# Start-up overlap around the second layer norm: scratch placement of its inverse deviation, order of the first rotary work on the vector and scalar engines, and the order of weight loads on the sync queue

A Trainium2 kernel in raw Bass, reviewed for correctness before it was run.

## The reference

~~~python
import numpy as np
import jax
import jax.numpy as jnp
def _softmax(x, axis=-1):
    return jax.nn.softmax(x, axis=axis)
def _gelu(x):
    return jax.nn.gelu(x, approximate=True)
def _silu(x):
    return jax.nn.silu(x)
def _sigmoid(x):
    return jax.nn.sigmoid(x)
def _layernorm(x, axis=-1, eps=1e-05):
    m = jnp.mean(x, axis=axis, keepdims=True)
    v = jnp.var(x, axis=axis, keepdims=True)
    return (x - m) / jnp.sqrt(v + eps)
def _scatter_add(tgt, idx, src, axis=0):
    return tgt.at[idx].add(src)
def _segment_sum(src, seg, n):
    return jax.ops.segment_sum(src, seg, n)
kernel_name = 'mk_adaln_d1_jaxref_r8_ec1303'
def setup_inputs(seed: int=0):
    np.random.seed(seed)
    _w = jnp.asarray
    def _L0_attn_setup():
        import jax, jax.numpy as jnp
        import numpy as np
        import math
        N_HEAD = 8
        def _rope(x):
            D = x.shape[-1]
            S = x.shape[-2]
            inv_freq = 1.0 / 10000.0 ** (jnp.arange(0, D, 2, dtype=jnp.float32) / D)
            t = jnp.arange(S, dtype=jnp.float32)
            freqs = jnp.repeat(t[:, None] * inv_freq[None, :], 2, axis=-1)
            cos = jnp.cos(freqs).astype(x.dtype)
            sin = jnp.sin(freqs).astype(x.dtype)
            xp = x.reshape(*x.shape[:-1], D // 2, 2)
            rot = jnp.stack((-xp[..., 1], xp[..., 0]), axis=-1).reshape(x.shape)
            return x * cos + rot * sin
        def _row_linear(x, Wo):
            B, S, P = x.shape
            E = Wo.shape[0]
            x = jnp.swapaxes(x, 1, 2).reshape(B, S, P)
            x = jnp.einsum('bsp,ep->bse', x, Wo)
            x = x.reshape(B, E, -1)
            return jnp.swapaxes(x, 1, 2)
        key = jax.random.key(seed)
        k0, k1, k2, k3, k4 = jax.random.split(key, 5)
        B, S, E, P = (4, 256, 128, 128)
        std = 1.0 / math.sqrt(E)
        return {'emb': jax.random.normal(k0, (B, S, E), dtype=jnp.float32), 'W1': jax.random.normal(k1, (P, E), dtype=jnp.float32) * std, 'W2': jax.random.normal(k2, (P, E), dtype=jnp.float32) * std, 'W3': jax.random.normal(k3, (P, E), dtype=jnp.float32) * std, 'Wo': jax.random.normal(k4, (E, P), dtype=jnp.float32) * std}
    _L0_attn_in = _L0_attn_setup()
    def _L0_ffn_setup():
        import jax, jax.numpy as jnp
        import numpy as np
        DIM = 128
        DEPTH = 6
        HEADS = 16
        DIM_HEAD = 64
        WINDOW = 32
        INNER = HEADS * DIM_HEAD
        DIM_INNER = int(DIM * 4 * 2 / 3)
        QK_SCALE = 8.0
        def shift_tokens(t):
            a, s = jnp.split(t, 2, -1)
            s = jnp.pad(s, ((0, 0), (1, 0), (0, 0)))[:, :-1]
            return jnp.concatenate([a, s], -1)
        def l2norm(t):
            return t / jnp.maximum(jnp.linalg.norm(t, axis=-1, keepdims=True), 1e-12)
        def rotate_half(x):
            x1, x2 = jnp.split(x, 2, -1)
            return jnp.concatenate([-x2, x1], -1)
        def rotary_tables(n):
            half = jnp.arange(0, DIM_HEAD, 2, dtype=jnp.float32)
            inv_freq = 1.0 / 10000.0 ** (half / DIM_HEAD)
            t = jnp.arange(n, dtype=jnp.float32)
            freqs = t[:, None] * inv_freq[None, :]
            freqs = jnp.concatenate([freqs, freqs], -1)
            base_scale = (half + 0.4 * DIM_HEAD) / (1.4 * DIM_HEAD)
            power = (t - n // 2) / (WINDOW // 2)
            scale = base_scale[None, :] ** power[:, None]
            scale = jnp.concatenate([scale, scale], -1)
            return (freqs, scale)
        def local_attention(q, k, v):
            b, h, n, d = q.shape
            w = WINDOW
            nw = n // w
            bq = q.reshape(b, h, nw, w, d)
            bk = k.reshape(b, h, nw, w, d)
            bv = v.reshape(b, h, nw, w, d)
            def look(t):
                p = jnp.pad(t, ((0, 0), (0, 0), (1, 0), (0, 0), (0, 0)))
                return jnp.concatenate([p[:, :, :nw], p[:, :, 1:]], axis=3)
            bk2, bv2 = (look(bk), look(bv))
            seq = jnp.arange(n).reshape(nw, w)
            seq_p = jnp.pad(seq, ((1, 0), (0, 0)), constant_values=-1)
            jt = jnp.concatenate([seq_p[:nw], seq_p[1:]], axis=1)
            it = seq[:, :, None]
            jb = jt[:, None, :]
            mask = (it < jb) | (it > jb + w) | (jb == -1)
            sim = jnp.einsum('bhwie,bhwje->bhwij', bq, bk2) * QK_SCALE
            sim = jnp.where(mask, -jnp.finfo(sim.dtype).max, sim)
            attn = jax.nn.softmax(sim, -1)
            out = jnp.einsum('bhwij,bhwje->bhwie', attn, bv2)
            return out.reshape(b, h, n, d)
        def attn_layer(x, Wqkv, qs, ksc, Wo):
            b, n, _ = x.shape
            qkv = x @ Wqkv
            q, k, v = jnp.split(qkv, 3, -1)
            sh = lambda t: t.reshape(b, n, HEADS, DIM_HEAD).transpose(0, 2, 1, 3)
            q, k, v = (sh(q), sh(k), sh(v))
            q = l2norm(q) * qs
            k = l2norm(k) * ksc
            freqs, scale = rotary_tables(n)
            cos, sin = (jnp.cos(freqs), jnp.sin(freqs))
            q = q * cos * scale + rotate_half(q) * sin * scale
            inv = 1.0 / scale
            k = k * cos * inv + rotate_half(k) * sin * inv
            out = local_attention(q, k, v)
            out = out.transpose(0, 2, 1, 3).reshape(b, n, INNER)
            return out @ Wo
        def ffn_layer(x, g, bln, W1, b1, W2, b2):
            mu = x.mean(-1, keepdims=True)
            var = ((x - mu) ** 2).mean(-1, keepdims=True)
            xn = (x - mu) / jnp.sqrt(var + 1e-05) * g + bln
            hg = xn @ W1 + b1
            a, gate = jnp.split(hg, 2, -1)
            return a * jax.nn.gelu(gate, approximate=False) @ W2 + b2
        key = jax.random.key(seed)
        ks = jax.random.split(key, 8)
        B, N = (2, 256)
        init = lambda k, shape: jax.random.normal(k, shape, jnp.float32) * 0.02
        return {'x': jax.random.normal(ks[0], (B, N, DIM), jnp.float32), 'Wqkv': init(ks[1], (DEPTH, DIM, 3 * INNER)), 'q_scale': jnp.ones((DEPTH, DIM_HEAD), jnp.float32), 'k_scale': jnp.ones((DEPTH, DIM_HEAD), jnp.float32), 'Wo': init(ks[2], (DEPTH, INNER, DIM)), 'ln_g': jnp.ones((DEPTH, DIM), jnp.float32), 'ln_b': jnp.zeros((DEPTH, DIM), jnp.float32), 'W1': init(ks[3], (DEPTH, DIM, 2 * DIM_INNER)), 'b1': jnp.zeros((DEPTH, 2 * DIM_INNER), jnp.float32), 'W2': init(ks[4], (DEPTH, DIM_INNER, DIM)), 'b2': jnp.zeros((DEPTH, DIM), jnp.float32)}
    _L0_ffn_in = _L0_ffn_setup()
    _L0_c = _w((lambda *s: np.random.randn(*s).astype(np.float32) * 0.05)(8, 128))
    _L0_wmod = _w((lambda *s: np.random.randn(*s).astype(np.float32) * 0.05)(128, 6 * 128) * 128 ** (-0.5))
    _d = {'L0_attn_emb': _L0_attn_in['emb'], 'L0_attn_W1': _L0_attn_in['W1'], 'L0_attn_W2': _L0_attn_in['W2'], 'L0_attn_W3': _L0_attn_in['W3'], 'L0_attn_Wo': _L0_attn_in['Wo'], 'L0_ffn_Wqkv': _L0_ffn_in['Wqkv'], 'L0_ffn_q_scale': _L0_ffn_in['q_scale'], 'L0_ffn_k_scale': _L0_ffn_in['k_scale'], 'L0_ffn_Wo': _L0_ffn_in['Wo'], 'L0_ffn_ln_g': _L0_ffn_in['ln_g'], 'L0_ffn_ln_b': _L0_ffn_in['ln_b'], 'L0_ffn_W1': _L0_ffn_in['W1'], 'L0_ffn_b1': _L0_ffn_in['b1'], 'L0_ffn_W2': _L0_ffn_in['W2'], 'L0_ffn_b2': _L0_ffn_in['b2'], 'L0_c': _L0_c, 'L0_wmod': _L0_wmod}
    _x0 = _d['L0_attn_emb']
    _d['L0_attn_emb'] = jax.random.normal(jax.random.fold_in(jax.random.key(seed), 1), (8, 256, 128), dtype=_x0.dtype)
    del _x0
    return _d
def reference(L0_attn_emb, L0_attn_W1, L0_attn_W2, L0_attn_W3, L0_attn_Wo, L0_ffn_Wqkv, L0_ffn_q_scale, L0_ffn_k_scale, L0_ffn_Wo, L0_ffn_ln_g, L0_ffn_ln_b, L0_ffn_W1, L0_ffn_b1, L0_ffn_W2, L0_ffn_b2, L0_c, L0_wmod):
    def _L0_attn_ref(emb, W1, W2, W3, Wo):
        import jax, jax.numpy as jnp
        import numpy as np
        import math
        N_HEAD = 8
        def _rope(x):
            D = x.shape[-1]
            S = x.shape[-2]
            inv_freq = 1.0 / 10000.0 ** (jnp.arange(0, D, 2, dtype=jnp.float32) / D)
            t = jnp.arange(S, dtype=jnp.float32)
            freqs = jnp.repeat(t[:, None] * inv_freq[None, :], 2, axis=-1)
            cos = jnp.cos(freqs).astype(x.dtype)
            sin = jnp.sin(freqs).astype(x.dtype)
            xp = x.reshape(*x.shape[:-1], D // 2, 2)
            rot = jnp.stack((-xp[..., 1], xp[..., 0]), axis=-1).reshape(x.shape)
            return x * cos + rot * sin
        def _row_linear(x, Wo):
            B, S, P = x.shape
            E = Wo.shape[0]
            x = jnp.swapaxes(x, 1, 2).reshape(B, S, P)
            x = jnp.einsum('bsp,ep->bse', x, Wo)
            x = x.reshape(B, E, -1)
            return jnp.swapaxes(x, 1, 2)
        B, S, E = emb.shape
        P = W1.shape[0]
        H = N_HEAD
        D = P // H
        q = jnp.einsum('bse,pe->bsp', emb, W1).reshape(B, H, S, D)
        k = jnp.einsum('bse,pe->bsp', emb, W2).reshape(B, H, S, D)
        v = jnp.einsum('bse,pe->bsp', emb, W3).reshape(B, H, S, D)
        q = _rope(q)
        k = _rope(k)
        scores = jnp.einsum('bhqd,bhkd->bhqk', q, k).astype(jnp.float32) / math.sqrt(H)
        attn = jax.nn.softmax(scores, axis=-1).astype(v.dtype)
        out = jnp.einsum('bhqk,bhkd->bhqd', attn, v)
        out = jnp.swapaxes(out, 1, 2).reshape(B, S, P)
        return _row_linear(out, Wo)
    def _L0_ffn_ref(x, Wqkv, q_scale, k_scale, Wo, ln_g, ln_b, W1, b1, W2, b2):
        import jax, jax.numpy as jnp
        import numpy as np
        DIM = 128
        DEPTH = 6
        HEADS = 16
        DIM_HEAD = 64
        WINDOW = 32
        INNER = HEADS * DIM_HEAD
        DIM_INNER = int(DIM * 4 * 2 / 3)
        QK_SCALE = 8.0
        def shift_tokens(t):
            a, s = jnp.split(t, 2, -1)
            s = jnp.pad(s, ((0, 0), (1, 0), (0, 0)))[:, :-1]
            return jnp.concatenate([a, s], -1)
        def l2norm(t):
            return t / jnp.maximum(jnp.linalg.norm(t, axis=-1, keepdims=True), 1e-12)
        def rotate_half(x):
            x1, x2 = jnp.split(x, 2, -1)
            return jnp.concatenate([-x2, x1], -1)
        def rotary_tables(n):
            half = jnp.arange(0, DIM_HEAD, 2, dtype=jnp.float32)
            inv_freq = 1.0 / 10000.0 ** (half / DIM_HEAD)
            t = jnp.arange(n, dtype=jnp.float32)
            freqs = t[:, None] * inv_freq[None, :]
            freqs = jnp.concatenate([freqs, freqs], -1)
            base_scale = (half + 0.4 * DIM_HEAD) / (1.4 * DIM_HEAD)
            power = (t - n // 2) / (WINDOW // 2)
            scale = base_scale[None, :] ** power[:, None]
            scale = jnp.concatenate([scale, scale], -1)
            return (freqs, scale)
        def local_attention(q, k, v):
            b, h, n, d = q.shape
            w = WINDOW
            nw = n // w
            bq = q.reshape(b, h, nw, w, d)
            bk = k.reshape(b, h, nw, w, d)
            bv = v.reshape(b, h, nw, w, d)
            def look(t):
                p = jnp.pad(t, ((0, 0), (0, 0), (1, 0), (0, 0), (0, 0)))
                return jnp.concatenate([p[:, :, :nw], p[:, :, 1:]], axis=3)
            bk2, bv2 = (look(bk), look(bv))
            seq = jnp.arange(n).reshape(nw, w)
            seq_p = jnp.pad(seq, ((1, 0), (0, 0)), constant_values=-1)
            jt = jnp.concatenate([seq_p[:nw], seq_p[1:]], axis=1)
            it = seq[:, :, None]
            jb = jt[:, None, :]
            mask = (it < jb) | (it > jb + w) | (jb == -1)
            sim = jnp.einsum('bhwie,bhwje->bhwij', bq, bk2) * QK_SCALE
            sim = jnp.where(mask, -jnp.finfo(sim.dtype).max, sim)
            attn = jax.nn.softmax(sim, -1)
            out = jnp.einsum('bhwij,bhwje->bhwie', attn, bv2)
            return out.reshape(b, h, n, d)
        def attn_layer(x, Wqkv, qs, ksc, Wo):
            b, n, _ = x.shape
            qkv = x @ Wqkv
            q, k, v = jnp.split(qkv, 3, -1)
            sh = lambda t: t.reshape(b, n, HEADS, DIM_HEAD).transpose(0, 2, 1, 3)
            q, k, v = (sh(q), sh(k), sh(v))
            q = l2norm(q) * qs
            k = l2norm(k) * ksc
            freqs, scale = rotary_tables(n)
            cos, sin = (jnp.cos(freqs), jnp.sin(freqs))
            q = q * cos * scale + rotate_half(q) * sin * scale
            inv = 1.0 / scale
            k = k * cos * inv + rotate_half(k) * sin * inv
            out = local_attention(q, k, v)
            out = out.transpose(0, 2, 1, 3).reshape(b, n, INNER)
            return out @ Wo
        def ffn_layer(x, g, bln, W1, b1, W2, b2):
            mu = x.mean(-1, keepdims=True)
            var = ((x - mu) ** 2).mean(-1, keepdims=True)
            xn = (x - mu) / jnp.sqrt(var + 1e-05) * g + bln
            hg = xn @ W1 + b1
            a, gate = jnp.split(hg, 2, -1)
            return a * jax.nn.gelu(gate, approximate=False) @ W2 + b2
        for i in range(DEPTH):
            x = attn_layer(shift_tokens(x), Wqkv[i], q_scale[i], k_scale[i], Wo[i]) + x
            x = ffn_layer(shift_tokens(x), ln_g[i], ln_b[i], W1[i], b1[i], W2[i], b2[i]) + x
        return x
    x = L0_attn_emb
    mod = (_silu(L0_c) @ L0_wmod).reshape(L0_c.shape[0], 6, 1, -1)
    sa, ca, ga, sb, cb, gb = (mod[:, 0], mod[:, 1], mod[:, 2], mod[:, 3], mod[:, 4], mod[:, 5])
    ga = (2 * (ga >= 0) - 1) * jnp.maximum(jnp.abs(ga), 0.25)
    gb = (2 * (gb >= 0) - 1) * jnp.maximum(jnp.abs(gb), 0.25)
    h = _layernorm(x, axis=-1) * (1 + ca) + sa
    x = x + ga * _L0_attn_ref(h, L0_attn_W1, L0_attn_W2, L0_attn_W3, L0_attn_Wo)
    h = _layernorm(x, axis=-1) * (1 + cb) + sb
    x = x + gb * _L0_ffn_ref(h, L0_ffn_Wqkv, L0_ffn_q_scale, L0_ffn_k_scale, L0_ffn_Wo, L0_ffn_ln_g, L0_ffn_ln_b, L0_ffn_W1, L0_ffn_b1, L0_ffn_W2, L0_ffn_b2)
    return x
_drawn_inputs = setup_inputs
def setup_inputs(seed=0):
    import zlib
    import numpy as np
    out = dict(_drawn_inputs(seed))
    spreads = {'L0_ffn_q_scale': (1.0, 0.6),
     'L0_ffn_k_scale': (1.0, 0.6),
     'L0_ffn_ln_g': (1.0, 0.6),
     'L0_ffn_ln_b': (0.0, 0.8),
     'L0_ffn_b1': (0.0, 0.8),
     'L0_ffn_b2': (0.0, 0.655)}
    factors = {'L0_ffn_W1': 7.423, 'L0_ffn_W2': 7.286}
    for name, (base, spread) in spreads.items():
        noise = np.random.default_rng([zlib.crc32(name.encode()), seed]).standard_normal(out[name].shape)
        drawn = base * np.exp(spread * noise) if base else spread * noise
        out[name] = jnp.asarray(drawn.astype(out[name].dtype))
    for name, factor in factors.items():
        out[name] = (out[name] * factor).astype(out[name].dtype)
    return out
~~~

## The kernel before

This version passed the check below.

Parts that the change does not touch are left out, as marked.

~~~python
from contextlib import ExitStack
import concourse.bass as bass
from concourse import mybir
ACT = mybir.ActivationFunctionType
ALU = mybir.AluOpType
AX = mybir.AxisListType
F32 = mybir.dt.float32
BF16 = mybir.dt.bfloat16
F32R = mybir.dt.float32r
P = 128
B, N, E = 8, 256, 128
T = B * N
DEPTH = 6
AH, AD = 8, 16
AG = E // AD
AW = 32
AT = N // AH
H, D = 16, 64
INNER = H * D
W = 32
SPAN = 64
U = N // P
HC = H // 2
VD = D + 1
ON = 66
VW = (H // 2) * (D + 1) + 8
HID = 341
HT = [(0, 128), (128, 128), (256, HID - 256)]
SLOTS = DEPTH * B
LAG = 3
CH = 512
NC = T // CH
HP = N + 1
NEG = -1e30
CREDIT = 8
LAST_BANKS = {SLOTS - 3: (7, 6, 1), SLOTS - 2: (4, 5, 2), SLOTS - 1: (7, 6, 1)}
C_ID, C_MEAN, C_SUM2, C_MASK = 0, 128, 256, 384
C_ROPE = C_MASK + 2 * SPAN
C_ROPE1 = C_ROPE + U * 4 * D
C_END = C_ROPE1 + AG * AT
L_G, L_B, L_B2, L_BA, L_BG, L_END = 0, 1, 2, 4, 7, 10
def build(nc, xT, w1s, w2s, w3T, woT, cT, wmod, wqkv, scales, wo, params, w1, w2, consts, out):
    with ExitStack() as ctx:
        def sb(name, shape, dt=F32):
            return ctx.enter_context(nc.sbuf_tensor(name, shape, dt))
        def sem(name):
            return ctx.enter_context(nc.semaphore(name))
# ... lines 48 to 71 left out
        v_nat = sb("v_nat", [P, 2, H // 2, VD])
        x_hi = sb("x_hi", [P, U, P], F32R)
        x_lo = sb("x_lo", [P, U, P], F32R)
        norm2 = sb("norm2", [P, 2 * H])
        norml = sb("norml", [P, 2 * H])
        rnorm = sb("rnorm", [P, 2 * H])
        rmax = sb("rmax", [P, H])
        rden = sb("rden", [P, H])
        f_a1 = sb("f_a1", [P, 2, CH])
        f_a2 = sb("f_a2", [P, CH])
        f_a3 = sb("f_a3", [P, NC, CH])
        f_x, f_c = f_a1[:, 0, 0:N], f_a1[:, 0, N:2 * N]
        f_y, f_r = f_a1[:, 1, 0:N], f_a1[:, 1, N:2 * N]
        f_sq = f_a2[:, 0:N]
        f_ga = f_a3[:, :, :].rearrange("p a b -> p (a b)").rearrange("p (k i t) -> p k i t", k=2, i=4)
        f_g, f_a = f_ga[:, 0, 0:3, :], f_ga[:, 1, 0:3, :]
        f_hi = sb("f_hi", [P, N], F32R)
        f_lo = sb("f_lo", [P, N], F32R)
        arena = sb("arena", [P, 14 * 1024])
        def take(at, *shape):
            n = 1
            for s in shape:
                n *= s
            assert at + n <= 14 * 1024
            v = arena[:, at:at + n]
            if len(shape) == 2:
                v = v.rearrange("p (a b) -> p a b", a=shape[0])
            elif len(shape) == 3:
                v = v.rearrange("p (a b c) -> p a b c", a=shape[0], b=shape[1])
            return v
        t_cos = take(0, U, 2, INNER)
        t_sin = take(4096, 2, INNER)
        sq = take(6144, 2, INNER)
        q_t = take(8192, H // 2, P)
        s_sb = take(9216, 2, HC, SPAN)
        p_t = take(10240, H // 2, P)
        o_n = take(11264, INNER)
        o_t = take(12288, H // 2, N)
        ln_xc = take(2048, NC, CH)
        ln_sq = take(4096, NC, CH)
        ln_r = take(6144, NC, CH)
        a_h = take(0, T)
        a_q = take(2048, AG, T // 4)
        a_k = take(6144, AG, T // 4)
        a_w1 = take(11264, AG, 2 * AD)
        a_w2 = take(11520, AG, 2 * AD)
        a_w3 = take(11776, E)
        a_wo = take(11904, E)
        a_cT = take(12032, B)
        a_sil = take(12040, B)
        a_wm = take(12288, 6 * E)
        a_v = (v_sb[:, :, :, :].rearrange("p u w c -> p (u w c)")[:, 0:4 * 2 * AH * 2 * AW]
               .rearrange("p (j i k d) -> p j i k d", j=4, i=2 * AH, k=2))
        a_qs = f_a1[:, 0, :].rearrange("p (k c t) -> p k c t", k=2, c=2)
        a_ks = f_a1[:, 1, :].rearrange("p (k t) -> p k t", k=2)
        a_vs = f_a2[:, :].rearrange("p (k j h d) -> p k j h d", k=2, j=4, h=2)
        a_p = take(0, 8, N)
        a_pts = [h[:, 0:2048].rearrange("p (a b c) -> p a b c", a=8, b=2) for h in (h1, h0)]
        a_of = take(10240, 2, P)
        a_o = f_a3[:, :, :].rearrange("p j (c b h d) -> p j c b h d", c=2, b=2, h=AH)
        a_o_i = f_a3[:, :, :].rearrange("p j (c i d) -> p j c i d", c=2, d=AD)
        a_max = sb("a_max", [P, 8])
        a_nmax = sb("a_nmax", [P, 8])
        a_rden = sb("a_rden", [P, 2, 4])
        ps = ctx.enter_context(nc.psum_tensor("ps", [P, 8, 512], F32))
        def pair_of_banks(g):
            return ps[:, 2 * g:2 * g + 2, :]
        names = """
        const_loaded x_loaded a_loaded c_loaded mean_loaded mod_loaded w_a_loaded w_1_loaded w_2_loaded w_q_loaded w_s_loaded
        p_n_loaded p_h_loaded p_o_loaded zeroed bf_ready
        silu_e silu_1 silu_r silu_ready mod_mm mod_ready gate_abs gate_sign
        ln_mean ln_centred ln_squared ln_var ln_log ln_rstd ln_normed ln_scaled
        a_zeroed a_v_mm a_v_ready a_proj a_roped a_summed a_k_ready a_staged a_v_staged a_scored a_maxed
        a_negated a_exped
        a_turned a_pt_ready a_pv a_o_copied a_o_turned a_recip a_o_ready a_out_mm x1_ready h0_ready
        f_shifted f_mean f_centred f_squared f_var f_log f_rstd f_normed f_scaled
        f_high f_split w1_high w1_ready
        f_gate_up f_value_up f_gated f_prod f_down f_done
        w_high wq_ready wk_ready wv_ready rope_even rope_odd x_high x_split q_proj k_proj v_proj squared roped
        normed guarded logged inverted rope_added q_scaled k_scaled q_turned k_turned q_copied k_copied v_copied v_moved
        scored maxed centred exped p_turned p_copied attended recip o_normed
        o_turned o_copied projected att_done final_done stored pe_waited pool_waited
        """.split()
        s = {n: sem(n) for n in names}
        x1_c = x1[:, :].rearrange("p (c t) -> p c t", c=NC)
        def ln_mean(pe, c):
            pe.matmul(ps[:, c, :], mean_w, x1_c[:, c, :], start=True, stop=True).then_inc(s["ln_mean"], 1)
        def ln_var(pe, c, k):
            pe.wait_ge(s["ln_squared"], NC * k + c + 1)
            pe.matmul(ps[:, 4 + c, :], mean_w, ln_sq[:, c, :], start=True, stop=True).then_inc(s["ln_var"], 1)
        def ln_centre(dve, c, k):
            dve.wait_ge(s["ln_mean"], NC * k + c + 1)
            dve.tensor_tensor(ln_xc[:, c, :], x1_c[:, c, :], ps[:, c, :], ALU.subtract).then_inc(s["ln_centred"], 1)
        def ln_divide(dve, c, k):
            dve.wait_ge(s["ln_rstd"], NC * k + c + 1)
            dve.wait_ge(s["ln_centred"], NC * k + c + 1)
            dve.tensor_tensor(ln_xc[:, c, :], ln_xc[:, c, :], ln_r[:, c, :], ALU.mult).then_inc(s["ln_normed"], 1)
        def ln_square(act, c, k):
            act.wait_ge(s["ln_centred"], NC * k + c + 1)
            act.activation(ln_sq[:, c, :], ln_xc[:, c, :], ACT.Square).then_inc(s["ln_squared"], 1)
        def ln_inverse(act, c, k):
            act.wait_ge(s["ln_var"], NC * k + c + 1)
            act.activation(ln_r[:, c, :], ps[:, 4 + c, :], ACT.Ln, bias=1e-5).then_inc(s["ln_log"], 1)
            act.wait_ge(s["ln_log"], NC * k + c + 1)
            act.activation(ln_r[:, c, :], ln_r[:, c, :], ACT.Exp, scale=-0.5).then_inc(s["ln_rstd"], 1)
        credited = """
        f_shifted f_mean f_centred f_squared f_var f_log f_rstd f_normed f_scaled
# ... lines 179 to 190 left out
        def snap(engine, value):
            return value if isinstance(value, int) else engine.snap(value)
        block = ctx.enter_context(nc.Block())
        @block.sync
        def _(sp):
# ... lines 196 to 204 left out
            sp.dma_start(a_wo, woT).then_inc(s["a_loaded"], 16)
            def load_qkv(layer):
                sp.wait_ge(s["wv_ready"], CREDIT + 16 * layer)
                sp.dma_start(wqkv_sb[:, :], wqkv[layer, :, :]).then_inc(s["w_q_loaded"], 16)
                sp.wait_ge(s["rope_odd"], CREDIT + B * layer)
                sp.dma_start(scl[:, :, :], scales[layer, :, :].unsqueeze(0).to_broadcast([P, 4, D]))\
                  .then_inc(s["w_s_loaded"], 16)
            def load_out(layer):
                sp.wait_ge(s["projected"], CREDIT + B * layer)
                sp.dma_start(wo_sb[:, :, :], wo[layer, :, :].rearrange("(c p) e -> p c e", p=P))\
                  .then_inc(s["w_a_loaded"], 16)
            def load_up(layer):
                sp.wait_ge(s["w1_ready"], CREDIT + B * layer)
                sp.dma_start(w1_sb[:, :], w1[layer, :, :]).then_inc(s["w_1_loaded"], 16)
            def load_norm(layer):
                sp.wait_ge(s["f_scaled"], CREDIT + B * layer)
                sp.dma_start(par[:, L_G:L_B2], params[layer, :, L_G:L_B2]).then_inc(s["p_n_loaded"], 16)
            def load_hidden(layer):
                sp.wait_ge(s["f_prod"], CREDIT + 3 * B * layer)
                sp.dma_start(par[:, L_BA:L_END], params[layer, :, L_BA:L_END]).then_inc(s["p_h_loaded"], 16)
            def load_down(layer):
                sp.wait_ge(s["f_down"], CREDIT + B * layer)
                sp.dma_start(w2_sb[:, 0:2, :], w2[layer, 0:256, :].rearrange("(c p) e -> p c e", p=P))\
                  .then_inc(s["w_2_loaded"], 16)
                sp.dma_start(w2_sb[0:HT[2][1], 2, :], w2[layer, 256:HID, :]).then_inc(s["w_2_loaded"], 16)
                sp.wait_ge(s["f_done"], CREDIT + B * layer)
                sp.dma_start(par[:, L_B2:L_BA], params[layer, :, L_B2:L_BA]).then_inc(s["p_o_loaded"], 16)
            def move_v(pair, m):
                n = 2 * pair + m
                moved = CREDIT + 16 * (18 * pair + 10 * m)
                sp.wait_ge(s["v_copied"], CREDIT + n + 1)
                sp.wait_ge(s["v_moved"], moved)
                sp.wait_ge(s["attended"], CREDIT + 2 * n - 2)
                for w in range(4):
                    for c in range(2):
                        lo, hi = max(W * (w - 1), 0), W * (w + 1)
                        sp.dma_start(v_sb[D * c + SPAN - (hi - lo):D * c + SPAN, m, w, 0:H // 2 * VD],
                                     v_nat[lo:hi, c, :, :].rearrange("p h d -> p (h d)"))\
                          .then_inc(s["v_moved"], 16)
            def carry_v(pair):
                moved, done = CREDIT + 16 * (18 * pair + 8), CREDIT + 4 * pair
                sp.wait_ge(s["v_moved"], moved)
                sp.wait_ge(s["attended"], done)
                for c in range(2):
                    sp.dma_start(v_sb[D * c:D * c + W, 1, 0, 0:H // 2 * VD],
                                 v_sb[D * c + W:D * c + SPAN, 0, 3, 0:H // 2 * VD]).then_inc(s["v_moved"], 16)
            def two_steps(pair):
                move_v(pair, 0)
                carry_v(pair)
                move_v(pair, 1)
            def layer_body(layer, more):
                first = snap(sp, layer * B)
                if more:
                    load_qkv(layer + 1)
                load_up(layer)
                load_out(layer)
                two_steps(snap(sp, first + 1))
                load_norm(layer)
                two_steps(snap(sp, first + 2))
                load_hidden(layer)
                two_steps(snap(sp, first + 3))
                load_down(layer)
                with sp.Fori(LAG, B if more else B - 1) as b:
                    two_steps(sp.snap(first + b + 1))
            load_qkv(0)
            sp.wait_ge(s["zeroed"], 6)
            two_steps(0)
            layer_body(0, True)
            with sp.Fori(1, DEPTH - 1) as layer:
                layer_body(layer, True)
            layer_body(DEPTH - 1, False)
            for first, end in ((0, 2), (2, 4), (4, 6), (6, 7), (7, 8)):
                sp.wait_ge(s["final_done"], end)
                sp.dma_start(out[:, N * first:N * end], x1[:, N * first:N * end]).then_inc(s["stored"], 16)
            sp.wait_ge(s["stored"], 16 * 5)
        @block.gpsimd
        def _(pool):
            pool.memset(v_sb[:, :, :, :], 1.0).then_inc(s["a_zeroed"], 1)
            pool.memset(v_nat[:, :, :, :], 1.0).then_inc(s["zeroed"], 1)
            pool.memset(w1_hi[:, :, :].bitcast(F32), 0.0).then_inc(s["zeroed"], 1)
            pool.memset(w1_lo[:, :, :].bitcast(F32), 0.0).then_inc(s["zeroed"], 1)
            pool.memset(k_t[:, :, :], 0.0).then_inc(s["zeroed"], 1)
            def low(pair, m):
                n = 2 * pair + m
                col = (pair & (B - 1)) * HP + P * m
                pool.wait_ge(s["x_high"], CREDIT + 2 * n + 2)
                pool.tensor_tensor(x_lo[0:64, m, :], h0[0:64, bass.ds(col + 1, P)],
                                   x_hi[0:64, m, :].bitcast(F32), ALU.subtract).then_inc(s["x_split"], 1)
                pool.wait_ge(s["x_split"], CREDIT + 2 * n + 1)
                pool.tensor_tensor(x_lo[64:128, m, :], h0[64:128, bass.ds(col, P)],
                                   x_hi[64:128, m, :].bitcast(F32), ALU.subtract).then_inc(s["x_split"], 1)
                pool.wait_ge(s["x_split"], CREDIT + 2 * n + 2)
            def rotate(pair, m, j):
                n = 2 * pair + m
                pool.wait_ge(s["roped"], CREDIT + 4 * n + 2 * j + 2)
                pool.tensor_tensor(t_cos[:, m, j, :], t_cos[:, m, j, :], t_sin[:, j, :], ALU.add)\
                    .then_inc(s["rope_added"], 1)
            def scale(pair, m):
                n = 2 * pair + m
                pool.wait_ge(s["inverted"], CREDIT + n + 1)
                for j, done in ((0, "q_scaled"), (1, "k_scaled")):
                    pool.wait_ge(s["rope_added"], CREDIT + 2 * n + j + 1)
                    x = t_cos[:, m, j, :].rearrange("p (h d) -> p h d", h=H)
                    pool.tensor_tensor(x, x, rnorm[:, H * j:H * j + H].unsqueeze(2).to_broadcast([P, H, D]),
                                       ALU.mult).then_inc(s[done], 1)
            def table(layer, m):
# ... lines 311 to 335 left out
            def rest(f):
                pool.wait_ge(s["f_high"], CREDIT + f + 1)
                pool.tensor_tensor(f_lo[:, :], f_y, f_hi[:, :].bitcast(F32), ALU.subtract).then_inc(s["f_split"], 1)
            def slot(g, norm=True, ahead=True, more=True, after=None, layer=None):
                f = g - 2
                if norm:
# ... lines 342 to 350 left out
                if ahead:
# ... lines 352 to 358 left out
                    if after == 6:
                        split_weights(layer, 1)
                    if more:
                        low(g + 2, 0)
                if norm:
# ... lines 364 to 410 left out
            with pool.Fori(SLOTS - 5, SLOTS - 2) as g:
                slot(pool.snap(g))
            slot(SLOTS - 2, more=False)
            slot(SLOTS - 1, ahead=False)
            for f in (SLOTS - 2, SLOTS - 1):
# ... lines 416 to 419 left out
        def _(pe):
            pe.wait_ge(s["mean_loaded"], 16)
            pe.wait_ge(s["x_loaded"], 16)
            for c in range(NC):
                ln_mean(pe, c)
            pe.wait_ge(s["mod_loaded"], 16)
# ... lines 426 to 428 left out
            mm.then_inc(s["mod_mm"], 1)
            for c in range(NC):
                if c == NC - 1:
                    pe.wait_ge(s["mod_ready"], 1)
                ln_var(pe, c, 0)
# ... lines 434 to 440 left out
            for n, w in enumerate((a_w1, a_w2)):
                for g in range(AG):
# ... lines 443 to 445 left out
                    for j in range(4):
                        mm = pe.matmul(ps[32 * j:32 * j + 32, i % 4, :], w[:, g, :],
                                       a_h[:, CH * j:CH * j + CH], start=True, stop=True)
                    mm.then_inc(s["a_proj"], 1)
            for g in range(AG):
# ... lines 451 to 483 left out
            def a_attend(i, k):
                pe.wait_ge(s["a_pt_ready"], CREDIT + 2 * i + 2)
                pe.wait_ge(s["a_v_staged"], i + 1)
                if not (isinstance(i, int) and i == 0):
                    pe.wait_ge(s["a_o_copied"], i)
                for c in range(2):
# ... lines 490 to 495 left out
            def a_turn_o(i):
# ... lines 497 to 500 left out
                mm.then_inc(s["a_o_turned"], 1)
            def a_step(i, k, turn_before=True, attend_before=True, more=True):
                if more:
                    a_scores(i + 1, 1 - k, 0)
                a_turn(i, 0)
                if turn_before:
                    a_turn_o(i - 2)
                if attend_before:
                    a_attend(i - 1, 1 - k)
                if more:
                    a_scores(i + 1, 1 - k, 1)
                a_turn(i, 1)
# ... lines 513 to 519 left out
            a_step(2 * AH - 2, 0)
            a_step(2 * AH - 1, 1, more=False)
            a_turn_o(2 * AH - 2)
            a_attend(2 * AH - 1, 1)
# ... lines 524 to 596 left out
            def scores(pair, m, g):
# ... lines 598 to 602 left out
                for w in range(2):
                    first = int(m == 0 and w == 0)
                    for c in range(2):
                        r = slice(D * c, D * c + D)
# ... lines 607 to 657 left out
            def project_out(pair, half):
                if half == 0:
                    pe.wait_ge(s["o_copied"], CREDIT + 2 * pair + 2)
                    pe.wait_ge(s["w_a_loaded"], 16 * layer_of(pair) + 16)
                    pe.wait_ge(s["centred"], CREDIT + 4 * pair + 5 if not isinstance(pair, int) or pair < SLOTS - 1
                               else CREDIT + 4 * pair + 4)
                for c in range(4 * half, 4 * half + 4):
# ... lines 665 to 768 left out
            q(0, 0)
            pe.wait_ge(s["ln_log"], 2 * NC)
            k(0, 0)
            v(0, 0)
# ... lines 773 to 798 left out
        def _(act):
            act.preload_act_table_set("natural_log_exp_and_others")
            act.wait_ge(s["c_loaded"], 16)
            act.activation(a_sil, a_cT, ACT.Exp, scale=-1.0).then_inc(s["silu_e"], 1)
            for c in range(NC):
                ln_square(act, c, 0)
            act.wait_ge(s["mod_mm"], 1)
            act.activation(mod[:, :, :].rearrange("p k b -> p (k b)"), ps[:, 7, 0:6 * B], ACT.Copy)\
               .then_inc(s["mod_ready"], 1)
            for c in range(NC):
                ln_inverse(act, c, 0)
            def round_weights(layer, j):
# ... lines 811 to 866 left out
            def square_of(pair, m, j):
# ... lines 868 to 870 left out
                act.activation(sq[:, j, :], pair_of_banks((1, 3)[j]).rearrange("p a b -> p (a b)"),
                               ACT.Square).then_inc(s["squared"], 1)
            def inverse_norms(pair, m):
                n = 2 * pair + m
                act.wait_ge(s["guarded"], CREDIT + n + 1)
# ... lines 876 to 940 left out
            def gates(f, gate_2=7, gates_01=1):
                act.wait_ge(s["p_h_loaded"], 16 * layer_of(f) + 16)
                act.wait_ge(s["f_prod"], CREDIT + 3 * f)
                for i in (2, 0, 1):
# ... lines 945 to 947 left out
                    act.activation(f_g[0:size, i, :], ps[0:size, gate_2 if i == 2 else gates_01, N * (i % 2):][:, 0:N],
                                   ACT.Gelu, bias=par[0:size, L_BG + i:L_BG + i + 1]).then_inc(s["f_gated"], 1)
            def slot(g, ff=True, norm=True, out=True, ahead=True, more=True, after=None, layer=None):
                if ff:
                    act.preload_act_table_set("gelu_and_others")
# ... lines 953 to 970 left out
                if ahead:
                    copy_v(g + 1, 0)
                    inverse_norms(g + 1, 0)
                exps(g, 1, 0)
                if norm:
                    round_norm(g - 2)
                if after == 6:
                    round_weights(layer, 0)
                if after == 2:
                    round_up(layer)
                copy_p(g, 1, 0)
                exps(g, 1, 1)
                if more:
                    high(g + 2, 0)
                copy_p(g, 1, 1)
                if after == 6:
                    round_weights(layer, 1)
                if ahead:
                    square_of(g + 1, 1, 0)
                if out:
                    square(g - 1)
                if ahead:
                    square_of(g + 1, 1, 1)
                    copy_k(g + 1, 0)
                if out:
                    inverse_deviation(g - 1)
                if ahead:
                    copy_q(g + 1, 0)
                copy_o(g, 1)
                if ahead:
                    copy_v(g + 1, 1)
                    inverse_norms(g + 1, 1)
            ln_square(act, 0, 1)
            ln_square(act, 1, 1)
            ln_inverse(act, 0, 1)
            ln_square(act, 2, 1)
            ln_inverse(act, 1, 1)
            ln_square(act, 3, 1)
            act.wait_ge(s["zeroed"], 6)
            act.wait_ge(s["h0_ready"], 1)
            high(0, 0)
            high(0, 1)
            ln_inverse(act, 2, 1)
            ln_inverse(act, 3, 1)
            square_of(0, 0, 0)
            square_of(0, 0, 1)
            copy_v(0, 0)
            act.wait_ge(s["h0_ready"], B)
            high(1, 0)
            inverse_norms(0, 0)
            square_of(0, 1, 0)
            square_of(0, 1, 1)
            copy_k(0, 0)
            copy_q(0, 0)
            copy_v(0, 1)
            inverse_norms(0, 1)
            slot(0, ff=False, norm=False, out=False)
            slot(1, ff=False, norm=False)
            slot(2, ff=False, after=2, layer=0)
            with act.Fori(0, DEPTH - 1) as layer:
                first = act.snap(layer * B)
                with act.Fori(LAG, 6) as b:
                    slot(act.snap(first + b))
                slot(act.snap(first + 6), after=6, layer=layer + 1)
                slot(act.snap(first + 7), after=7, layer=layer + 1)
                with act.Fori(8, 10) as b:
                    slot(act.snap(first + b))
                slot(act.snap(first + 10), after=2, layer=layer + 1)
            with act.Fori(SLOTS - 5, SLOTS - 2) as g:
                slot(act.snap(g))
            slot(SLOTS - 2, more=False)
            slot(SLOTS - 1, ahead=False, more=False)
            act.preload_act_table_set("gelu_and_others")
            gates(SLOTS - 3, 7, 6)
            round_norm(SLOTS - 2)
            shift(SLOTS - 1)
            square(SLOTS - 1)
            act.preload_act_table_set("natural_log_exp_and_others")
            inverse_deviation(SLOTS - 1, ps[:, 3, N:2 * N])
            act.preload_act_table_set("gelu_and_others")
            gates(SLOTS - 2, 4, 5)
            round_norm(SLOTS - 1)
            gates(SLOTS - 1, 7, 6)
        @block.vector
        def _(dve):
            for name in credited:
                dve.sem_inc(s[name], CREDIT)
            dve.wait_ge(s["silu_e"], 1)
            dve.tensor_scalar(a_sil, a_sil, 1.0, None, ALU.add).then_inc(s["silu_1"], 1)
            dve.wait_ge(s["silu_1"], 1)
# ... lines 1061 to 1063 left out
            dve.wait_ge(s["x_loaded"], 16)
            for c in range(NC):
                ln_centre(dve, c, 0)
            dve.wait_ge(s["mod_ready"], 1)
# ... lines 1068 to 1096 left out
            for n, dst in enumerate((a_q, a_k)):
                for g in range(AG):
                    i = n * AG + g
                    dve.wait_ge(s["a_proj"], i + 1)
                    dve.tensor_tensor(dst[:, g, :].rearrange("p (i t) -> p i t", t=AT),
                                      ps[:, i % 4, :].rearrange("p (i t) -> p i t", t=AT),
                                      tab[:, g, :].unsqueeze(1).to_broadcast([P, CH // AT, AT]), ALU.mult)\
                       .then_inc(s["a_roped"], 1)
            def a_stage(i, k):
                if not isinstance(i, int) or i >= 2:
                    dve.wait_ge(s["a_scored"], CREDIT + 2 * i - 2)
                dve.tensor_copy(a_qs[:, k, :, :].rearrange("p c (g t) -> p c g t", g=AG),
# ... lines 1109 to 1125 left out
            def a_normalise(i):
# ... lines 1127 to 1130 left out
                dve.tensor_tensor(a_o_i[:, :, :, bass.ds(i, 1), :].rearrange("p j c i d -> p c j (i d)"),
                                  o[:, :, :, 0:AD], a_rden[:, :, :].unsqueeze(3).to_broadcast([P, 2, 4, AD]),
                                  ALU.mult).then_inc(s["a_o_ready"], 1)
            def a_step(i, k, turned=True, attended=True, more=True, stage=True):
                if stage:
                    a_stage(i + 2, k)
                if more:
                    a_maximum(i + 1, 0)
                if turned:
                    a_normalise(i - 2)
                if attended:
                    a_copy_o(i - 1)
                if more:
                    a_maximum(i + 1, 1)
            dve.wait_ge(s["a_roped"], 2 * AG)
            dve.wait_ge(s["a_k_ready"], AG)
            a_stage(0, 0)
            a_stage(1, 1)
            a_maximum(0, 0)
            a_maximum(0, 1)
            a_step(0, 0, turned=False, attended=False)
            a_step(1, 1, turned=False)
            with dve.Fori(1, AH - 1) as two:
                a_step(dve.snap(2 * two), 0)
                a_step(dve.snap(2 * two + 1), 1)
            a_step(2 * AH - 2, 0, stage=False)
            a_step(2 * AH - 1, 1, more=False, stage=False)
            a_normalise(2 * AH - 2)
            a_copy_o(2 * AH - 1)
            a_normalise(2 * AH - 1)
            def a_residual(c):
                dve.wait_ge(s["a_out_mm"], c + 1)
                for b in (2 * c, 2 * c + 1):
                    dve.scalar_tensor_tensor(x1[:, N * b:N * b + N], ps[:, c, N * (b % 2):][:, 0:N],
                                             gate[:, 0, b:b + 1], x1[:, N * b:N * b + N], ALU.mult, ALU.add)\
                       .then_inc(s["x1_ready"], 1)
            def modulate(c):
                ln_divide(dve, c, 1)
                dve.wait_ge(s["ln_normed"], NC + c + 1)
                for b in (2 * c, 2 * c + 1):
                    dve.tensor_scalar(h0[:, HP * b + 1:HP * b + HP], xc[:, N * b:N * b + N], mod[:, 4, b:b + 1],
                                      mod[:, 3, b:b + 1], ALU.mult, ALU.add).then_inc(s["h0_ready"], 1)
            a_residual(0)
            a_residual(1)
            ln_centre(dve, 0, 1)
            a_residual(2)
            ln_centre(dve, 1, 1)
            a_residual(3)
            ln_centre(dve, 2, 1)
            dve.wait_ge(s["zeroed"], 6)
            modulate(0)
            ln_centre(dve, 3, 1)
            for c in range(1, NC):
                modulate(c)
            def rope_products(pair, m, j):
                n = 2 * pair + m
                dve.wait_ge(s["rope_odd" if m else "rope_even"], CREDIT + pair + 1)
                dve.wait_ge(s["q_proj" if j == 0 else "k_proj"], CREDIT + n + 1)
                dve.wait_ge(s["q_turned" if j == 0 else "k_turned"], CREDIT + n - 1)
                dve.wait_ge(s["rope_added"], CREDIT + 2 * n - 1 + j)
                src = pair_of_banks((1, 3)[j])
                tc, ts = rope[:, m, 2 * j, :], rope[:, m, 2 * j + 1, :]
                dve.tensor_tensor(t_cos[:, m, j, :].rearrange("p (h d) -> p h d", h=H),
                                  src.rearrange("p a (h d) -> p (a h) d", h=8),
                                  tc.unsqueeze(1).to_broadcast([P, H, D]), ALU.mult).then_inc(s["roped"], 1)
                dve.tensor_tensor(t_sin[:, j, :].rearrange("p (h s d) -> p h s d", h=H, s=2),
                                  src.rearrange("p a (h s d) -> p (a h) s d", h=8, s=2)[:, :, ::-1, :],
                                  ts.rearrange("p (s d) -> p s d", s=2).unsqueeze(1)
                                  .to_broadcast([P, H, 2, D // 2]), ALU.mult).then_inc(s["roped"], 1)
            def norms(pair, m):
                n = 2 * pair + m
                for j in range(2):
                    dve.wait_ge(s["squared"], CREDIT + 2 * n + 1 + j)
                    dve.wait_ge(s["logged"], CREDIT + n)
                    dve.tensor_reduce(norm2[:, H * j:H * j + H], sq[:, j, :].rearrange("p (h d) -> p h d", h=H),
                                      AX.X, ALU.add).then_inc(s["normed"], 1)
                dve.wait_ge(s["normed"], CREDIT + 2 * n + 2)
                dve.tensor_scalar(norm2[:, :], norm2[:, :], 1e-24, None, ALU.max).then_inc(s["guarded"], 1)
            def centre(pair, m, g):
                n = 2 * pair + m
                dve.wait_ge(s["scored"], CREDIT + 2 * n + g + 1)
                src = pair_of_banks(2 * g)[:, :, 0:4 * SPAN].rearrange("p a (h k) -> p a h k", h=4)
                mx = rmax[:, HC * g:HC * g + HC].rearrange("p (h a) -> p a h", a=2)
                dve.tensor_reduce(mx, src, AX.X, ALU.max)\
                   .then_inc(s["maxed"], 1)
                dve.wait_ge(s["maxed"], CREDIT + 2 * n + g + 1)
                dve.wait_ge(s["p_turned"], CREDIT + 2 * n)
                dve.tensor_tensor(s_sb[:, g, :, :].rearrange("p (h a) k -> p a h k", a=2), src,
                                  mx.unsqueeze(3).to_broadcast([P, 2, 4, SPAN]), ALU.subtract).then_inc(s["centred"], 1)
            def normalise(pair, m, g):
                n = 2 * pair + m
                dve.wait_ge(s["attended"], CREDIT + 2 * n + g + 1)
                o = pair_of_banks(2 - g)[:, :, 0:4 * ON].rearrange("p a (h k) -> p a h k", h=4)
                rd = rden[:, HC * g:HC * g + HC].rearrange("p (a h) -> p a h", a=2)
# ... lines 1225 to 1249 left out
                    dve.scalar_tensor_tensor(f_a[0:size, i, :],
                                             (value_2 if i == 2 else values_01[:, N * i:N * i + N])[0:size],
                                             par[0:size, L_BA + i:L_BA + i + 1], f_g[0:size, i, :],
                                             ALU.add, ALU.mult).then_inc(s["f_prod"], 1)
            def add(f, bank=0):
                dve.wait_ge(s["f_down"], CREDIT + f + 1)
                dve.wait_ge(s["p_o_loaded"], 16 * layer_of(f) + 16)
                dve.scalar_tensor_tensor(of_sequence(h0, f), ps[:, bank, 0:N], par[:, L_B2:L_B2 + 1],
                                         of_sequence(h1, f), ALU.add, ALU.add).then_inc(s["f_done"], 1)
            def slot(g, out=True, ff=True, ahead=True):
                centre(g, 0, 0)
                centre(g, 0, 1)
                if ahead:
                    rope_products(g + 1, 0, 0)
                    rope_products(g + 1, 0, 1)
                if out:
                    residual(g - 1)
                if ff:
                    products(g - LAG)
                normalise(g, 0, 0)
                normalise(g, 0, 1)
                if ahead:
                    norms(g + 1, 0)
                centre(g, 1, 0)
                centre(g, 1, 1)
                if ahead:
                    rope_products(g + 1, 1, 0)
                    rope_products(g + 1, 1, 1)
                if ff:
                    add(g - LAG)
                if out:
                    subtract_mean(g - 1)
                normalise(g, 1, 0)
                normalise(g, 1, 1)
                if ahead:
                    norms(g + 1, 1)
            def final(b):
                dve.wait_ge(s["f_done"], CREDIT + SLOTS - B + b + 1)
                dve.scalar_tensor_tensor(x1[:, N * b:N * b + N], h0[:, HP * b + 1:HP * b + HP], gate[:, 1, b:b + 1],
                                         x1[:, N * b:N * b + N], ALU.mult, ALU.add).then_inc(s["final_done"], 1)
            dve.wait_ge(s["h0_ready"], B)
            dve.wait_ge(s["a_pt_ready"], CREDIT + 4 * AH)
            dve.wait_ge(s["a_pv"], CREDIT + 2 * AH)
            for m in range(U):
                rope_products(0, m, 0)
                rope_products(0, m, 1)
                norms(0, m)
            dve.memset(h1[:, :].rearrange("p (b t) -> p b t", b=B)[:, :, 0:1], 0.0)
            slot(0, out=False, ff=False)
            with dve.Fori(1, LAG) as g:
                slot(dve.snap(g), ff=False)
            with dve.Fori(LAG, SLOTS - 1) as g:
                slot(dve.snap(g))
            slot(SLOTS - 1, ahead=False)
            def last(f):
                a, b, c = LAST_BANKS[f]
                products(f, ps[:, c, :], ps[:, a, N:2 * N])
            for b in range(B - LAG):
                final(b)
            last(SLOTS - 3)
            residual(SLOTS - 1)
            add(SLOTS - 3, 7)
            final(B - 3)
            subtract_mean(SLOTS - 1, 3)
            last(SLOTS - 2)
            add(SLOTS - 2, 4)
            final(B - 2)
            last(SLOTS - 1)
            add(SLOTS - 1, 7)
            final(B - 1)
def constants():
    import numpy as np
    f = np.float32
    c = np.zeros((P, C_END), f)
    c[:, C_ID:C_ID + P] = np.eye(P, dtype=f)
    c[:, C_MEAN:C_MEAN + P] = f(1 / 128)
    i = np.arange(P)
    c[:, C_SUM2:C_SUM2 + P] = (i[:, None] // 32 == i[None] // 32) & (i[:, None] % 16 == i[None] % 16)
    slot = np.arange(SPAN)[None]
    place = (i % W)[:, None]
    for first in range(2):
        seen = (slot >= place) & (slot <= place + W) & (slot >= W * first * (i % D < W)[:, None])
        at = C_MASK + SPAN * first
        c[:, at:at + SPAN] = np.where(seen, f(0), f(NEG))
    half = np.arange(0, D, 2, dtype=f)
    inv = f(1) / f(10000.0) ** (half / f(D))
    t = np.arange(N, dtype=f)
# ... lines 1337 to 1350 left out
    c[:, C_ROPE1:] = np.tile(both.transpose(2, 1, 0).reshape(2 * AD, AG * AT), (4, 1))
    return c
def kernel(**inputs):
# ... lines 1354 to 1385 left out
    args = [nc.dram_tensor(n, a.shape, mybir.dt.from_np(a.dtype), kind="ExternalInput").ap()
            for n, a in arrays.items()]
    out = nc.dram_tensor("out", (E, T), F32, kind="ExternalOutput").ap()
# ... lines 1389 to 1392 left out
~~~

## The change

The change shortens the transition from the first attention block into the six-layer stack. The rotary products and norms of the first half-sequence are issued before the modulation of sequences 2 to 7, so the tensor and GpSimd engines get work sooner. To allow this, `ln_r` moves out of the region that `sq` uses. On the sync queue the layer-0 up and output weights are fetched during the first attention, and the next layer's QKV load moves behind the loads the current layer needs first.

~~~diff
--- before.py
+++ after.py
@@ -108,9 +108,9 @@
         o_n = take(11264, INNER)
         o_t = take(12288, H // 2, N)
         ln_xc = take(2048, NC, CH)
         ln_sq = take(4096, NC, CH)
-        ln_r = take(6144, NC, CH)
+        ln_r = take(12288, NC, CH)
         a_h = take(0, T)
         a_q = take(2048, AG, T // 4)
         a_k = take(6144, AG, T // 4)
         a_w1 = take(11264, AG, 2 * AD)
@@ -253,21 +253,24 @@
                 carry_v(pair)
                 move_v(pair, 1)
             def layer_body(layer, more):
                 first = snap(sp, layer * B)
-                if more:
-                    load_qkv(layer + 1)
-                load_up(layer)
-                load_out(layer)
+                if not isinstance(layer, int) or layer > 0:
+                    load_up(layer)
+                    load_out(layer)
                 two_steps(snap(sp, first + 1))
                 load_norm(layer)
                 two_steps(snap(sp, first + 2))
                 load_hidden(layer)
                 two_steps(snap(sp, first + 3))
                 load_down(layer)
+                if more:
+                    load_qkv(layer + 1)
                 with sp.Fori(LAG, B if more else B - 1) as b:
                     two_steps(sp.snap(first + b + 1))
             load_qkv(0)
+            load_up(0)
+            load_out(0)
             sp.wait_ge(s["zeroed"], 6)
             two_steps(0)
             layer_body(0, True)
             with sp.Fori(1, DEPTH - 1) as layer:
@@ -1013,12 +1016,12 @@
             ln_inverse(act, 2, 1)
             ln_inverse(act, 3, 1)
             square_of(0, 0, 0)
             square_of(0, 0, 1)
+            inverse_norms(0, 0)
             copy_v(0, 0)
             act.wait_ge(s["h0_ready"], B)
             high(1, 0)
-            inverse_norms(0, 0)
             square_of(0, 1, 0)
             square_of(0, 1, 1)
             copy_k(0, 0)
             copy_q(0, 0)
@@ -1179,10 +1182,8 @@
             ln_centre(dve, 2, 1)
             dve.wait_ge(s["zeroed"], 6)
             modulate(0)
             ln_centre(dve, 3, 1)
-            for c in range(1, NC):
-                modulate(c)
             def rope_products(pair, m, j):
                 n = 2 * pair + m
                 dve.wait_ge(s["rope_odd" if m else "rope_even"], CREDIT + pair + 1)
                 dve.wait_ge(s["q_proj" if j == 0 else "k_proj"], CREDIT + n + 1)
@@ -1286,15 +1287,18 @@
             def final(b):
                 dve.wait_ge(s["f_done"], CREDIT + SLOTS - B + b + 1)
                 dve.scalar_tensor_tensor(x1[:, N * b:N * b + N], h0[:, HP * b + 1:HP * b + HP], gate[:, 1, b:b + 1],
                                          x1[:, N * b:N * b + N], ALU.mult, ALU.add).then_inc(s["final_done"], 1)
-            dve.wait_ge(s["h0_ready"], B)
             dve.wait_ge(s["a_pt_ready"], CREDIT + 4 * AH)
             dve.wait_ge(s["a_pv"], CREDIT + 2 * AH)
-            for m in range(U):
-                rope_products(0, m, 0)
-                rope_products(0, m, 1)
-                norms(0, m)
+            rope_products(0, 0, 0)
+            rope_products(0, 0, 1)
+            norms(0, 0)
+            for c in range(1, NC):
+                modulate(c)
+            rope_products(0, 1, 0)
+            rope_products(0, 1, 1)
+            norms(0, 1)
             dve.memset(h1[:, :].rearrange("p (b t) -> p b t", b=B)[:, :, 0:1], 0.0)
             slot(0, out=False, ff=False)
             with dve.Fori(1, LAG) as g:
                 slot(dve.snap(g), ff=False)
~~~

## The check

The check is the build for the chip, then a run in the instruction-level simulator with its race detector on. The run must end, and the outputs must be finite and agree with the reference within bounds. The ways it can end:

A. it passes
B. a data race: two accesses to the same memory (SBUF, PSUM or DRAM) that nothing orders, a PSUM bank conflict among them
C. a semaphore race: a wait that different increments can meet, or an increment or clear that is not ordered with a wait and can change what the wait sees
D. deadlock or hang: instructions wait on each other for ever, whether the build finds the cycle, the simulator stops, or the run times out
E. NaN or inf turns up in an output or on the way
F. wrong values: finite, but they differ from the reference by more than the check allows
G. a read of memory that was never written or still holds another tile's data, or an access out of bounds
H. the build refuses the kernel: no space, an operand or instruction that the hardware rules do not allow, or a check of the builder such as low-precision accumulation
I. the chip stops the program with an error

## The review, before the run

**`ln_r` at 12288.** The size is 4·512 = 2048, so it ends at 14336 = 14·1024 and passes the assert in `take`. It now shares space with `a_wm` (12288..13056) and `o_t`.
- Pass 0: ACT writes `ln_r` only after `act.wait_ge(s["mod_mm"], 1)`. That increment sits on the last matmul of the modulation, and matmuls complete in order, so `a_wm` has been read.
- Pass 1: `copy_o` first writes `o_t` in slot 0. This comes after DVE's `normalise`, which follows every `ln_divide`. Each `ln_divide` is closed by `dve.wait_ge(s["ln_normed"], NC + c + 1)`. Safe.

**Why the move is needed.** `square_of(0, 0, j)` writes `sq` (6144..8192) while `modulate(1..3)` still need `ln_r`. At the old address that would overwrite live data; at the new one it does not.

**Early `rope_products(0, 0, *)`.**
- `t_cos[:, 0]` is 0..2048 and does not touch `ln_xc` (2048..4096). The previous user, `a_p`, is closed by the `a_pt_ready` and `a_pv` waits, which still come first.
- `t_sin[:, 0]` is 4096..5120, which is `ln_sq` for c = 0, 1. The `q_proj` wait follows `high(0, 0)`, which ACT issues after `ln_inverse(1, 1)`, hence after both `ln_var` reads.
- `t_sin[:, 1]` covers c = 2, 3. `k_proj` follows `pe.wait_ge(s["ln_log"], 2 * NC)`. Safe.

**Deadlock at start-up.** Before `modulate(1..3)`, DVE needs `rope_even`, `q_proj`, `k_proj` and `squared` up to CREDIT+2. ACT issues both squares and `inverse_norms(0, 0)` before `act.wait_ge(s["h0_ready"], B)`. DVE issues `norms(0, 0)` before the modulations, and those need only `ln_rstd`, which ACT finished before the squares. No cycle is visible. The GpSimd prologue is hidden; one way to a cycle would be the layer-0 rotary table built after `low(1, 0)`, which is unlikely.

**Removed `dve.wait_ge(s["h0_ready"], B)`.**
- Read after write of `h0` in `residual`: `norms(0, 1)` waits for `squared` from `square_of(0, 1, *)`, which ACT issues after its own `h0_ready` wait. Ordered.
- Write after read: `rope_products(0, 1, 1)` writes `t_cos[:, 1, 1]` at 3072..4096, and `modulate(3)` reads `xc` at 3584..4096. No semaphore shown separates them. Reads by `modulate(0..2)` are covered by later `ln_normed` waits. Both accesses are on DVE's in-order queue, with two 1024-element products between them, so the value is safe. The visible vector self-waits mostly guard reads of freshly written data. This is the place that deserves the least trust: a detector demanding a semaphore even for a same-engine write after read would report it.

**Sync queue.**
- `load_up(0)` and `load_out(0)` wait only for CREDIT, which DVE adds at its start. Their targets alias no visible first-block view. `zeroed` still guards the `v_sb` moves.
- `load_up` and `load_out` run once per layer: by hand for layer 0, in the body for layers 1 to 5. The totals still match 16·layer+16.
- `load_qkv(layer + 1)` now follows `load_down(layer)`, whose last wait is met by the residual add in slot 8·layer+2. Weight rounding for the next layer is at slot 8·layer+6, so the load is early enough. Its waits, `wv_ready` at CREDIT+16(layer+1) and `rope_odd` at CREDIT+8(layer+1), concern the current layer and are already met. Further increments need this load, so no wait can be met by the wrong ones.

**PSUM.** `modulate` touches no bank. `q(0, 0)`, `k(0, 0)` and their readers keep the same waits. `inverse_norms(0, 0)` before `copy_v(0, 0)` changes no bank.

**Numerics and initialisation.** The arithmetic is unchanged. Every `ln_r` element is written by Ln and Exp before `ln_rstd` counts it.

Chances: A 74%, B 13%, C 2%, D 5%, E 1%, F 2%, G 1%, H 1%, I 1%.

Forecast: A

## The result

The version failed with a data race.

~~~text
RaceCondition: Single-core race (core 0)
WRITE(arena) without proper synchronization with prior op READ(arena) which is DVE instruction #221, but this WRITE is only synchronized with DVE instructions through #220.
Prior Instruction I-7480 : DVE TensorScalarPtr wait:S[ln_normed]>=8 out=[dt.float32@h0_set+1543:[[2056, 128], [1, 256]]] in=[dt.float32@arena_set+3584:[[14336, 128], [1, 256]], dt.float32@mod_set+38:[[48, 128], [1, 1]], dt.float32@mod_set+30:[[48, 128], [1, 1]]] op0=AluOpType.mult reverse0=False op1=AluOpType.add reverse1=False apply_transpose=False is_tensor_scalar_addr=False is_scalar_tensor_tensor=False is_tensor_tensor_scan=False negate_second_output=False  update:S[h0_ready]++1
Current Instruction I-7492 : DVE TensorTensor wait:S[rope_added]>=10 out=[dt.float32@arena_set+3072:[[14336, 128], [1, 1024]]] in=[dt.float32@ps_set+3072:[[4096, 128], [1, 1024]], dt.float32@rope_set+384:[[512, 128], [0, 16], [1, 64]]] op=AluOpType.mult  update:S[roped]++1
~~~

## The repair

A later version passed the same check. Against the failing version:

~~~diff
--- before.py
+++ after.py
@@ -1013,26 +1013,27 @@
             act.wait_ge(s["h0_ready"], 1)
             high(0, 0)
             high(0, 1)
             ln_inverse(act, 2, 1)
             ln_inverse(act, 3, 1)
             square_of(0, 0, 0)
             square_of(0, 0, 1)
             inverse_norms(0, 0)
             copy_v(0, 0)
-            act.wait_ge(s["h0_ready"], B)
+            act.wait_ge(s["h0_ready"], 2)
             high(1, 0)
             square_of(0, 1, 0)
             square_of(0, 1, 1)
             copy_k(0, 0)
             copy_q(0, 0)
             copy_v(0, 1)
             inverse_norms(0, 1)
+            act.wait_ge(s["h0_ready"], B)
             slot(0, ff=False, norm=False, out=False)
             slot(1, ff=False, norm=False)
             slot(2, ff=False, after=2, layer=0)
             with act.Fori(0, DEPTH - 1) as layer:
                 first = act.snap(layer * B)
                 with act.Fori(LAG, 6) as b:
                     slot(act.snap(first + b))
                 slot(act.snap(first + 6), after=6, layer=layer + 1)
                 slot(act.snap(first + 7), after=7, layer=layer + 1)
@@ -1289,18 +1290,19 @@
                 dve.scalar_tensor_tensor(x1[:, N * b:N * b + N], h0[:, HP * b + 1:HP * b + HP], gate[:, 1, b:b + 1],
                                          x1[:, N * b:N * b + N], ALU.mult, ALU.add).then_inc(s["final_done"], 1)
             dve.wait_ge(s["a_pt_ready"], CREDIT + 4 * AH)
             dve.wait_ge(s["a_pv"], CREDIT + 2 * AH)
             rope_products(0, 0, 0)
             rope_products(0, 0, 1)
             norms(0, 0)
             for c in range(1, NC):
                 modulate(c)
+            dve.wait_ge(s["h0_ready"], B)
             rope_products(0, 1, 0)
             rope_products(0, 1, 1)
             norms(0, 1)
             dve.memset(h1[:, :].rearrange("p (b t) -> p b t", b=B)[:, :, 0:1], 0.0)
             slot(0, out=False, ff=False)
             with dve.Fori(1, LAG) as g:
                 slot(dve.snap(g), ff=False)
             with dve.Fori(LAG, SLOTS - 1) as g:
                 slot(dve.snap(g))
~~~

## Which parts matter

Each of these was run through the same check:

- only the part of the repair at lines 1022 to 1022 (from `act.wait_ge(s["h0_ready"], B)`) of the failing version: failed with a data race, as before
- only the part of the repair at lines 1030 to 1030 (from `slot(0, ff=False, norm=False, out=False)`) of the failing version: failed with a data race, as before
- only the part of the repair at lines 1298 to 1298 (from `rope_products(0, 1, 0)`) of the failing version: passed the check

## Why

The fault is the deleted `dve.wait_ge(s["h0_ready"], B)` combined with the new order on the vector engine. In the failing version `for c in range(1, NC): modulate(c)` is followed directly by `rope_products(0, 1, 0)` and `rope_products(0, 1, 1)`, with no wait on the last modulation.

**The two instructions.** The prior instruction writes `h0_set+1543`. Since HP is 257, this is column HP·6+1, so it is the b = 6 half of `modulate(3)`. The operands agree: `mod_set+38` is 4·8+6, `mod_set+30` is 3·8+6, and the wait `ln_normed>=8` is NC+3+1. It reads `arena_set+3584` for 256 elements, which is `ln_xc` at 2048 plus 1536.

The current instruction writes `arena_set+3072` for 1024 elements. That is `t_cos[:, 1, 1, :]`. Its source `ps_set+3072` is bank pair 3, `rope_set+384` is m = 1 with 2j = 2, and `rope_added>=10` is CREDIT+2n−1+j with n = 1 and j = 1. So it is the first product of `rope_products(0, 1, 1)`. Its range 3072..4096 covers the 3584..3840 that the modulation reads.

**What was ordered.** `modulate(3)` first issues `ln_divide(dve, 3, 1)`, which raises `ln_normed` to 8. DVE then waits for that count. This fits "only synchronized with DVE instructions through #220", with the division as #220 and the b = 6 modulation as #221. The b = 7 modulation comes next and reads 3840..4096. By the same count it is equally unordered, but the message names only the first.

The later waits in `rope_products` add nothing. `rope_added` at 10 needs only the two m = 0 additions. `q_turned` and `k_turned` are asked for CREDIT+0. `q_proj` and `k_proj` at CREDIT+2 concern sequence 0, whose `high(0, 1)` ACT issues after `h0_ready` 1. The making of `rope_odd` and parts of the GpSimd and tensor prologues are hidden; the message shows that none of these waits carried the end of `modulate(3)`.

`rope_products(0, 1, 0)` is not reported because its `t_cos` range is 2048..3072. The modulations that read there finish within the prefix that the `ln_normed` wait already covers.

**Before the change**, the `h0_ready` wait stood ahead of every `rope_products`. It therefore ordered all `xc` reads before any write of `t_cos`.

**The repair.** The line that removes the fault is `dve.wait_ge(s["h0_ready"], B)` between the modulations and `rope_products(0, 1, 0)`. Each modulation adds one to `h0_ready`, so B = 8 is reached only when the b = 7 instruction completes. That closes both open reads before the overwrite. The increments come from earlier DVE instructions, so the wait cannot deadlock. The part runs decide this: that line alone passed.

The wait states a true completion order between the reads and the write. It is therefore a cure for the missing order and not a way to hide it.

Neither ACT part removes the race: each alone failed as before. Lowering ACT's wait to 2 lets `high(1, 0)` start once sequence 1 is modulated. The wait for B before `slot(0, ...)` keeps order for later sequences, since that slot issues `high(2, 0)`. They look like a scheduling gain, but no timing is shown.

The evidence does not settle whether the race would change any value. The move of `ln_r` and the reordered weight loads stayed in the passing version, so they are cleared as far as this check goes.

## On a chip

Harm on a chip looks unlikely, and no chip run is shown. In the code both accesses sit on one in-order vector queue, with the two 1024-element products of `rope_products(0, 1, 0)` between the last modulation and the overwrite. The Trainium skill's page "VectorE: DVE Perf Modes" reports stale same-engine reads after writes when no semaphore stands between, and says one intervening DVE op removes them; it gives no measurement of a write overtaking an earlier read.

## The review in hindsight

The review found the exact conflict but forecast A, with B at 13%. It wrote that `rope_products(0, 1, 1)` writes 3072..4096 while `modulate(3)` reads 3584..4096, and that "No semaphore shown separates them." It then judged "Both accesses are on DVE's in-order queue, with two 1024-element products between them, so the value is safe." It did call this "the place that deserves the least trust" and named a detector that might demand a semaphore, but gave that little weight.

The queue argument is about values, while the check includes a race detector that asks for an ordering. The supporting claim, "The visible vector self-waits mostly guard reads of freshly written data", was not tested against the deleted line. `dve.wait_ge(s["h0_ready"], B)` was a vector self-wait placed before `rope_products`, which reads PSUM and `rope` but never `h0`. At that spot, one overlap it closed was the reuse of `xc` by `t_cos`. GpSimd's `low` also waits on its own `x_split` between writes to disjoint partitions, where no fresh data is read.

Its other clearances, covering `ln_r`, the sync queue and deadlock, agree with the runs.

## What to carry to other kernels

When a change deletes a wait or moves work across it, list every overlap it closed, including an engine's own earlier reads of memory it is about to overwrite. Under this check, issue order on one engine did not count as order for a write after a read; a wait on the last reader's completion did. A wait on an earlier instruction of a pair, here the division before the modulation, covers only up to that instruction. If the analysis finds no semaphore between two accesses, weigh that against the race detector, not only against the value.
